# A change to a kernel

A Trainium2 kernel in raw Bass. Each change is traced through the code before it is run; then its result is given, and at the end why.

## The inputs

From the reference program:

~~~python
kernel_name = 'mk_flamingo_gated_d4_seqx_r4_4b5ea9'
~~~

The reference program's inputs, by name, type and shape:

~~~text
x: float32 [4, 512, 256]
ctx_1024: float32 [4, 64, 256]
mask_BxS_ff1: float32 [4, 512]
mask_BxS2_ik0: int32 [4, 64]
g_xattn: float32 [4]
g_ffn: float32 [4]
L0_xattn_Wf: float32 [256, 256]
L0_xattn_Wh: float32 [256, 256]
L0_xattn_b_att: float32 [256]
L0_xattn_v: float32 [256]
L0_xattn_W_ih0: float32 [1024, 512]
L0_xattn_W_hh0: float32 [1024, 256]
L0_xattn_b_ih0: float32 [1024]
L0_xattn_b_hh0: float32 [1024]
L0_xattn_W_ih1: float32 [1024, 256]
L0_xattn_W_hh1: float32 [1024, 256]
L0_xattn_b_ih1: float32 [1024]
L0_xattn_b_hh1: float32 [1024]
L0_ffn_w1: float32 [8, 256, 1024]
L0_ffn_b1: float32 [8, 1024]
L0_ffn_w2: float32 [8, 1024, 256]
L0_ffn_b2: float32 [8, 256]
L0_ffn_wr: float32 [256, 8]
L0_ffn_br: float32 [8]
L1_xattn_Wq_c: float32 [256, 256]
L1_xattn_bq_c: float32 [256]
L1_xattn_Wk_s: float32 [256, 256]
L1_xattn_bk_s: float32 [256]
L1_xattn_Wv_s: float32 [256, 256]
L1_xattn_bv_s: float32 [256]
L1_xattn_Wq_s: float32 [256, 256]
L1_xattn_bq_s: float32 [256]
L1_xattn_Wk_c: float32 [256, 256]
L1_xattn_bk_c: float32 [256]
L1_xattn_Wv_c: float32 [256, 256]
L1_xattn_bv_c: float32 [256]
L1_xattn_Wg: float32 [256, 512]
L1_xattn_bg: float32 [256]
L1_ffn_router_w: float32 [256, 8]
L1_ffn_w1: float32 [8, 256, 512]
L1_ffn_w3: float32 [8, 256, 512]
L1_ffn_w2: float32 [8, 512, 256]
L2_xattn_Ws: float32 [256, 256]
L2_xattn_W: float32 [256, 256]
L2_xattn_w: float32 [256, 1]
L2_xattn_b: float32 [1, 256]
L2_xattn_Wcw: float32 [1, 256]
L2_xattn_bcw: float32 [1]
L2_xattn_Wcb: float32 [1, 256]
L2_xattn_bcb: float32 [1]
L2_ffn_Wr: float32 [256, 8]
L2_ffn_br: float32 [8]
L2_ffn_W1: float32 [8, 256, 1024]
L2_ffn_b1: float32 [8, 1024]
L2_ffn_W2: float32 [8, 1024, 256]
L2_ffn_b2: float32 [8, 256]
L3_xattn_Wq: float32 [1024, 256]
L3_xattn_Wk: float32 [1024, 256]
L3_xattn_Wv: float32 [1024, 256]
L3_xattn_Wo: float32 [256, 1024]
L3_xattn_bo: float32 [256]
L3_ffn_rhs: float32 [256, 256]
~~~

## The kernel

This version passes the check below. Parts that the changes do not touch are left out, as marked.

~~~python
from contextlib import ExitStack
import concourse.bass as bass
from concourse import mybir
from concourse.alu_op_type import AluOpType as ALU
F32, BF16, F16, I32 = mybir.dt.float32, mybir.dt.bfloat16, mybir.dt.float16, mybir.dt.int32
ACT = mybir.ActivationFunctionType
AX = mybir.AxisListType
P = 128
B, S, C, D = 4, 512, 64, 256
N = B * S
K = D // P
E = 8
FW = 1024
# ... lines 14 to 16 left out
NG = 4 * D // P
QT = S // P
EPS = 1e-5
# ... lines 20 to 25 stand in the diff
WIDTH = dict(b_att=K, v=K, b_ih0=NG, b_hh0=NG, b_ih1=NG, b_hh1=NG, f0_b1=E * FW // P, f0_b2=E * K, f0_br=E,
             f2_b1=E * FW // P, f2_b2=E * K, f2_br=E, bq_c=K, bk_s=K, bv_s=K, bq_s=K, bk_c=K, bv_c=K, bg=K,
             ab=K, aw=K, wcw=K, wcb=K, bcw=1, bcb=1, bo=K, gx=4, gf=4)
VCOL, at = {}, 0
for name in VECS:
    VCOL[name] = at
    at += WIDTH[name]
NVEC = at
CONSTS = dict(ident=P, ones=P, mean=P, diag_b=B, before=E * E, upto=E * E, interp=S)
# ... lines 35 to 39 left out
class Line:
    def __init__(self, sem, steps):
        self.sem, self.n = sem, len(steps)
        self.pos = {s: i + 1 for i, s in enumerate(steps)}
        assert len(self.pos) == self.n
    def after(self, step, it=0):
        return self.sem, it * self.n + (self.pos[step] + 1)
    def before(self, it):
        return self.sem, it * self.n + 1
def build(nc, dram, out):
    ctx = ExitStack()
    with ctx:
        def sb(name, shape, dt=F32):
            return ctx.enter_context(nc.sbuf_tensor(name, shape, dt))
        def sem(name):
            return ctx.enter_context(nc.semaphore(name))
        def line(name, *steps):
            every_line[name.rsplit("_", 1)[1]].append(Line(sem(name), steps))
            return every_line[name.rsplit("_", 1)[1]][-1]
# ... lines 59 to 62 left out
        xT = sb("xT", [P, K, N])
        nT = sb("nT", [P, K, N])
        big = sb("big", [P, 2, 8192])
        wbuf = sb("wbuf", [P, 2, 4096])
        hist_h = sb("hist_h", [P, K, B, S + 1])
        hist_s = sb("hist_s", [P, K, B, S + 1])
        nb = sb("nb", [P, K, S])
        sq = sb("sq", [P, K, S])
        rstd = sb("rstd", [P, S])
        cst = sb("cst", [P, NCONST])
        vec = sb("vec", [P, NVEC])
# ... lines 74 to 79 stand in the diff
        def v_(name, i=0, n=1):
            return vec[:, VCOL[name] + i:VCOL[name] + i + n]
        ident, ones, mean_w = const("ident"), const("ones"), const("mean")
        def cols(t, off, shape, dt=F32):
            n = 1
            for s in shape:
                n *= s
            words = n * (2 if dt in (BF16, F16) else 4) // 4
            a = t[:, off:off + words]
            if dt != F32:
                a = a.bitcast(dt)
            if len(shape) == 2:
                a = a.rearrange("p (a b) -> p a b", a=shape[0])
            elif len(shape) == 3:
                a = a.rearrange("p (a b c) -> p a b c", a=shape[0], b=shape[1])
            return a
# ... lines 96 to 99 left out
        bigA, bigB, wflat = big[:, 0, :], big[:, 1, :], flat(wbuf)
        fh, fs, fn = flat(hist_h), flat(hist_s), flat(nT)
# ... lines 102 to 105 left out
        LN_PE, LN_ACT, LN_DVE = ("mean", "var"), ("squared", "std"), ("centered", "var_eps", "rstd", "normed")
        def ln_pe(pe, L, it, c):
# ... lines 108 to 110 left out
            pe.wait_ge(*L["act"].after("squared", it))
# ... lines 112 to 114 left out
        def ln_act(act, L, it):
            act.wait_ge(*L["dve"].after("centered", it))
            nc.scalar.activation(sq[:, :, :], nb[:, :, :], ACT.Square).then_inc(L["act"].sem, 1)
            act.wait_ge(*L["dve"].after("var_eps", it))
            nc.scalar.activation(rstd[:, :], rstd[:, :], ACT.Sqrt).then_inc(L["act"].sem, 1)
        def ln_dve(dve, L, it, c):
# ... lines 121 to 125 left out
            dve.wait_ge(*L["act"].after("std", it))
            nc.vector.reciprocal(rstd[:, :], rstd[:, :]).then_inc(L["dve"].sem, 1)
            dve.wait_ge(*L["dve"].after("rstd", it))
            nc.vector.tensor_tensor(nb[:, :, :], nb[:, :, :], over(rstd[:, :], K), ALU.mult).then_inc(L["dve"].sem, 1)
        def lines(name, **steps):
            return {e: line(f"{name}_{e}", *steps[e]) for e in steps}
        def finished(eng, L, iters=1):
            for e in L:
                eng.wait_ge(*L[e].before(iters))
# ... lines 135 to 142 left out
        whh = cols(wflat, 0, (2, K, 4 * D), F16)
        gat = cols(wflat, 2048, (2, 2, 4 * D), F16)
        wh = cols(wflat, 4096, (2, K, D), F16)
# ... lines 146 to 148 left out
        SLOT = {g: n for n, g in enumerate(sum(GROUPS.values(), ()))}
# ... lines 150 to 153 left out
        hp = sb("hp", [P, K, 2 * B], F16)
        def setup_sp(sp):
            sp.dma_start(vec[:, :], dram["vec"]).then_inc(in_small, 16)
# ... lines 157 to 159 left out
            sp.dma_start(xT[:, :, :], dram["xT"]).then_inc(in_x, 16)
            for dst, n in ((w_f, "w_f"), (w_at32, "w_at"), (w_x, "w_x"), (w_hh32, "w_hh"), (w_h32, "w_h")):
                sp.dma_start(dst, dram[n]).then_inc(in_rec, 16)
# ... lines 163 to 169 stand in the diff
            for a in range(K):
                for k in range(K):
                    i = nc.tensor.matmul(bank[a][:, 0:B * C], w_f[:, k, a * P:(a + 1) * P], ctxT[:, k, :],
# ... lines 173 to 180 left out
        def setup_act(act):
            act.wait_ge(in_small, 32)
            nc.scalar.activation(tgx[:, :], v_("gx", 0, 4), ACT.Tanh).then_inc(SU["act"].sem, 1)
            nc.scalar.activation(tgf[:, :], v_("gf", 0, 4), ACT.Tanh).then_inc(SU["act"].sem, 1)
            for a in range(K):
                act.wait_ge(*SU["pe"].after(f"fproj{a}"))
                nc.scalar.activation(fproj[:, a, :], bank[a][:, 0:B * C], ACT.Identity,
                                     bias=v_("b_att", a)).then_inc(SU["act"].sem, 1)
            for j in range(2):
                for u in range(2):
                    act.wait_ge(*SU["pe"].after(f"g{2 * j + u}"))
                    src, dst = bank[2 + 2 * j + u], g32[:, j, u * 512:(u + 1) * 512]
# ... lines 193 to 198 left out
        def setup_dve(dve):
            L = SU["dve"]
            dve.wait_ge(in_small, 32)
            nc.vector.tensor_tensor(b0[:, :], v_("b_ih0", 0, NG), v_("b_hh0", 0, NG), ALU.add).then_inc(L.sem, 1)
            nc.vector.tensor_tensor(b1[:, :], v_("b_ih1", 0, NG), v_("b_hh1", 0, NG), ALU.add).then_inc(L.sem, 1)
            nc.vector.tensor_copy(vrep[:, :, :], bcast(v_("v", 0, K), 32)).then_inc(L.sem, 1)
# ... lines 205 to 216 left out
            for n, src, dst in (("whh", w_hh32, whh), ("wh", w_h32, wh), ("gat", g32, gat)):
                if n == "gat":
                    dve.wait_ge(*SU["act"].after("g3"))
                else:
                    dve.wait_ge(*L.after("half_h"))
                nc.vector.tensor_copy(dst[:, 0], src).then_inc(L.sem, 1)
                dve.wait_ge(*L.after(f"{n}0"))
                nc.vector.tensor_tensor(src, src, dst[:, 0], ALU.subtract).then_inc(L.sem, 1)
# ... lines 225 to 230 stand in the diff
            pe.wait_ge(in_x, 16)
            pe.wait_ge(in_small, 32)
            finished(pe, {"act": SU["act"]})
            with pe.Fori(0, B) as c:
                pe.wait_ge(*XP["act"].before(c))
                pe.wait_ge(*XP["dve"].before(c))
# ... lines 237 to 245 left out
        def xproj_act(act):
            act.wait_ge(*SU["dve"].after("done"))
            with act.Fori(0, B) as c:
                ln_act(act, XP, c)
                for g in range(NG):
                    act.wait_ge(*XP["pe"].after(f"g{g}", c))
                    src, scale = bank[2 + g % 4][:, :], GS if g in (4, 5) else GS / 2
                    nc.scalar.activation(xp_hi[:, SLOT[g], bass.ds(c, 1), :].rearrange("p a s -> p (a s)"), src,
                                         ACT.Identity, bias=b0[:, g:g + 1], scale=scale).then_inc(XP["act"].sem, 1)
                    if g >= 2:
                        act.wait_ge(*XP["dve"].after(f"lo{g - 2}", c))
                    else:
                        act.wait_ge(*XP["pe"].after("var", c))
                    nc.scalar.activation(sq[:, g % 2, :], src, ACT.Identity, bias=b0[:, g:g + 1],
                                         scale=scale).then_inc(XP["act"].sem, 1)
        def xproj_dve(dve):
            dve.wait_ge(in_x, 16)
            with dve.Fori(0, B) as c:
                dve.wait_ge(*XP["pe"].before(c))
                ln_dve(dve, XP, c, c)
                for g in range(NG):
                    dve.wait_ge(*XP["act"].after(f"x{g}", c))
                    hi, lo = (t[:, SLOT[g], bass.ds(c, 1), :].rearrange("p a s -> p (a s)") for t in (xp_hi, xp_lo))
# ... lines 269 to 288 left out
        R = lines("rec", pool=("xp", "hist_h", "hist_s"), pe=("query0", "query1", "scores", "gates_f", "gates_ig", "gates_o"),
# ... lines 290 to 303 left out
        def rec_pe(pe):
# ... lines 305 to 307 left out
            with pe.Fori(0, S) as t:
                for lo in range(2):
                    pe.wait_ge(*R["dve"].after("h_lo" if lo else "h_hi", t))
                    for a in range(K):
                        pairs = [(k, part) for k in range(K) for part in range(2 - lo)]
# ... lines 313 to 367 left out
        def rec_act(act):
            nc.scalar.preload_act_table(ACT.Exp)
            with act.Fori(0, S) as t:
# ... lines 371 to 376 left out
                for u, (name, dst) in enumerate((("f", t_f), ("ig", t_ig), ("o", t_o))):
                    act.wait_ge(*R["pe"].after(f"gates_{name}", t))
                    n = len(GROUPS[name])
                    nc.scalar.activation(dst[:, :, :].rearrange("p g b -> p (g b)"), bank[3 + u][:, 0:n * B], ACT.Tanh,
                                         scale=1 / GS).then_inc(R["act"].sem, 1)
# ... lines 382 to 431 left out
        L2 = lines("lstm2", pe=tuple(f"g{g}" for g in range(NG)), act=(*(f"t{g}" for g in range(NG)), "tanh_c"),
# ... lines 433 to 453 left out
        def lstm2_act(act):
            rec_finished(act)
            with act.Fori(0, B) as c:
                act.wait_ge(*L2["dve"].before(c))
                for g in range(NG):
                    act.wait_ge(*L2["pe"].after(f"g{g}", c))
                    nc.scalar.activation(t2[:, g, :], bank[g % 4][:, :], ACT.Tanh, bias=b1[:, g:g + 1],
                                         scale=1.0 if g in (4, 5) else 0.5).then_inc(L2["act"].sem, 1)
                act.wait_ge(*L2["dve"].after("c", c))
                nc.scalar.activation(tc2, fc2, ACT.Tanh, scale=0.5).then_inc(L2["act"].sem, 1)
        def lstm2_dve(dve):
# ... lines 465 to 471 left out
            with dve.Fori(0, B) as c:
                s0 = hist_s[:, :, bass.ds(c, 1), 1:S + 1].rearrange("p k a s -> p k (a s)")
                dve.wait_ge(*L2["act"].after("t7", c))
                nc.vector.scalar_tensor_tensor(fc2, t2[:, 2:4, :], 1.0, s0, ALU.add, ALU.mult).then_inc(L2["dve"].sem, 1)
                nc.vector.scalar_tensor_tensor(ig2, t2[:, 0:2, :], 1.0, t2[:, 4:6, :], ALU.add,
                                               ALU.mult).then_inc(L2["dve"].sem, 1)
                dve.wait_ge(*L2["dve"].after("ig", c))
                nc.vector.scalar_tensor_tensor(fc2, fc2, 0.5, ig2, ALU.mult, ALU.add).then_inc(L2["dve"].sem, 1)
                dve.wait_ge(*L2["act"].after("tanh_c", c))
                nc.vector.scalar_tensor_tensor(ig2, t2[:, 6:8, :], 1.0, tc2, ALU.add, ALU.mult).then_inc(L2["dve"].sem, 1)
                dve.wait_ge(*L2["dve"].after("h", c))
                for k in range(K):
                    xs = xT[:, k, bass.ds(c * S, S)]
                    nc.vector.scalar_tensor_tensor(xs, ig2[:, k, :], tgh[:, 0:1], xs, ALU.mult,
                                                   ALU.add).then_inc(L2["dve"].sem, 1)
        wr = sb("wr", [P, K, E])
        T = N // P
# ... lines 489 to 491 left out
        m0, m1 = sb("m0", [P, T, E]), sb("m1", [P, T, E])
        r0, r1 = sb("r0", [P, T]), sb("r1", [P, T])
# ... lines 494 to 500 stand in the diff
        pair0, pair1 = cols(bigA, 2048, (T, E * E)), cols(bigA, 3072, (T, E * E))
        fo = sb("fo", [P, K, S])
        RANKED = ("gt", "equal", "tie", "pairs", "rank")
        SOFTMAX = ("max", "shift", "sum", "rsum", "probs")
        BEST2 = ("first", "second", "p1", "p2", "s1", "s2")
        ROUTE = [(*SOFTMAX, *RANKED, *BEST2, "s12", "rs12", "share", "gates"),
                 (*RANKED, *BEST2, "diff", "denom", "w1", "w2", "g1", "g2", "gates"),
                 (*SOFTMAX, *RANKED, "cum_in", "cum", "low", "first", "keep", "gates")]
# ... lines 509 to 531 stand in the diff
            def route_sp(sp):
                finished(sp, prev, prev_iters)
                sp.dma_start(wr[:, :, :], dram[f"f{n}_wr"]).then_inc(in_wr, 16)
                for half in range(2):
                    load_weights(sp, half, half)
                sp.wait_ge(*RT["act"].after("gT3"))
                sp.dma_start(gate_dram[n], gT).then_inc(out_gate, 16)
                sp.wait_ge(out_gate, 16 * (n + 1))
                for half in range(2):
                    load_gates(sp, half, half)
# ... lines 542 to 552 stand in the diff
                with pe.Fori(0, B) as c:
                    pe.wait_ge(*LR["dve"].before(c))
                    ln_pe(pe, LR, c, c)
                    pe.wait_ge(*LR["dve"].after("normed", c))
                    for q in range(QT):
                        for k in range(K):
                            i = nc.tensor.matmul(bank[2][:, q * E:(q + 1) * E], nb[:, k, q * P:(q + 1) * P], wr[:, k, :],
                                                 start=k == 0, stop=k == K - 1)
                    i.then_inc(LR["pe"].sem, 1)
# ... lines 562 to 566 left out
            def route_act(act):
# ... lines 568 to 579 left out
                    nc.scalar.activation(gT[:, b * S:(b + 1) * S], bank[3 + b][0:E, :], ACT.Copy).then_inc(RT["act"].sem, 1)
            def route_dve(dve):
                finished(dve, prev, prev_iters)
# ... lines 583 to 589 stand in the diff
                    if n == 1:
                        i = nc.vector.tensor_copy(dst, src)
                    else:
                        i = nc.vector.tensor_tensor(dst, src, over(v_(f"f{n}_br", 0, E), QT), ALU.add)
                    i.then_inc(LR["dve"].sem, 1)
                dve.wait_ge(*LR["dve"].before(B))
                L = RT["dve"]
                rank_by = lg
                if n != 1:
                    nc.vector.tensor_reduce(r0[:, :], lg[:, :, :], AX.X, ALU.max).then_inc(L.sem, 1)
                    dve.wait_ge(*L.after("max"))
                    nc.vector.tensor_tensor(lg[:, :, :], lg[:, :, :], bcast(r0[:, :], E), ALU.subtract).then_inc(L.sem, 1)
                    dve.wait_ge(*RT["act"].after("exp"))
                    nc.vector.tensor_reduce(r0[:, :], gates[:, :, :], AX.X, ALU.add).then_inc(L.sem, 1)
# ... lines 604 to 620 left out
                dve.wait_ge(*L.after("pairs"))
                nc.vector.tensor_reduce(rank[:, :, :], p0, AX.X, ALU.add).then_inc(L.sem, 1)
                dve.wait_ge(*L.after("rank"))
                if n == 2:
                    nc.vector.tensor_tensor(p0, p0, j_of, ALU.mult).then_inc(L.sem, 1)
                    dve.wait_ge(*L.after("cum_in"))
                    nc.vector.tensor_reduce(m0[:, :, :], p0, AX.X, ALU.add).then_inc(L.sem, 1)
# ... lines 628 to 641 left out
                nc.vector.tensor_reduce(r0[:, :], pair0[:, :, 0:E], AX.X, ALU.add).then_inc(L.sem, 1)
                nc.vector.tensor_reduce(r1[:, :], pair1[:, :, 0:E], AX.X, ALU.add).then_inc(L.sem, 1)
# ... lines 644 to 653 left out
                nc.vector.tensor_tensor(r1[:, :], r1[:, :], r0[:, :], ALU.subtract).then_inc(L.sem, 1)
# ... lines 655 to 659 left out
                nc.vector.tensor_tensor(r1[:, :], r1[:, :], r0[:, :], ALU.mult).then_inc(L.sem, 1)
                dve.wait_ge(*L.after("w2"))
                nc.vector.tensor_tensor(m0[:, :, :], m0[:, :, :], bcast(r0[:, :], E), ALU.mult).then_inc(L.sem, 1)
# ... lines 663 to 699 stand in the diff
                with act.Fori(0, E) as ex_:
# ... lines 701 to 747 stand in the diff
        w_g = cols(bigB, 3072, (2 * K, D))
        ctxb = sb("ctxb", [P, K, 2 * C])
        qcT, kcT = cols(bigA, 0, (K, S)), cols(bigA, 1024, (K, S))
        c2s, s2c = cols(bigA, 2048, (K, S)), cols(bigA, 3072, (K, S))
        vc = cols(bigA, 4096, (QT, D))
        gate1, mix = cols(bigA, 5120, (K, S)), cols(bigA, 6144, (K, S))
        ksT, qsT = cols(fh, 0, (K, C)), cols(fh, 128, (K, C))
        vs = fh[0:C, 256:512]
        s1 = cols(fh, 512, (QT, C))
        s2 = fh[0:C, 1024:1536]
        s1T = fh[0:C, 1536:2048]
# ... lines 759 to 886 left out
        def x1_dve(dve):
            L = X1["dve"]
            finished(dve, F0, E * B)
            nc.vector.tensor_scalar(bgh[:, :], v_("bg", 0, K), 0.5, None, ALU.mult).then_inc(X1C.sem, 1)
            nc.vector.tensor_scalar(tg1h[:, :], tgx[:, 1:2], 0.5, None, ALU.mult).then_inc(X1C.sem, 1)
            with dve.Fori(0, B) as c:
                dve.wait_ge(*X1["pe"].before(c))
                nc.vector.tensor_copy(ctxb[:, :, 0:C], ctxT[:, :, bass.ds(c * C, C)]).then_inc(L.sem, 1)
# ... lines 895 to 897 left out
                nc.vector.tensor_reduce(mx1[:, :], sc, AX.X, ALU.max).then_inc(L.sem, 1)
                dve.wait_ge(*X1["pe"].after("s2", c))
                nc.vector.tensor_reduce(mx2[0:C, :], bank[4][0:C, :], AX.X, ALU.max).then_inc(L.sem, 1)
                dve.wait_ge(*L.after("mx2", c))
                nc.vector.tensor_scalar(mx2[0:C, :], mx2[0:C, :], -SC1, None, ALU.mult).then_inc(L.sem, 1)
                nc.vector.tensor_tensor(s1, sc, bcast(mx1[:, :], C), ALU.subtract).then_inc(L.sem, 1)
                dve.wait_ge(*X1["act"].after("e1", c))
                nc.vector.tensor_reduce(sum1[:, :], s1, AX.X, ALU.add).then_inc(L.sem, 1)
# ... lines 906 to 920 left out
                nc.vector.tensor_tensor(mix, c2s, s2c, ALU.subtract).then_inc(L.sem, 1)
# ... lines 922 to 924 left out
                dve.wait_ge(*L.after("prod", c))
                nc.vector.scalar_tensor_tensor(mix, s2c, 2.0, mix, ALU.mult, ALU.add).then_inc(L.sem, 1)
                dve.wait_ge(*L.after("mix", c))
# ... lines 928 to 934 stand in the diff
        mask_i = cols(bigB, 1024, (1, B * C))[:, 0, :].bitcast(I32)
        mask = bigB[:, 1280:1536]
# ... lines 937 to 941 left out
        h2 = [cols(bigA, i * 1024, (K, S)) for i in range(NH2)]
        r2 = cols(bigA, 4096, (NR2, S))
        rhoT = bigA[0:C, 5632:6144]
        rho = cols(bigA, 6144, (QT, C))
# ... lines 946 to 949 left out
        ws = sb("ws", [P, 2, QT])
# ... lines 951 to 961 left out
        def x2_pe(pe):
            finished(pe, F1, E * B)
            pe.wait_ge(in_x2, 48)
            pe.wait_ge(*X2S["dve"].before(1))
# ... lines 966 to 1000 left out
        def x2_act(act):
# ... lines 1002 to 1011 left out
            with act.Fori(0, B) as c:
                ln_act(act, X2, c)
                act.wait_ge(*X2["pe"].after("feat1", c))
                for t in range(C):
                    if t >= NH2:
                        act.wait_ge(*X2["dve"].after(f"r{t - NH2}", c))
                    for a in range(K):
                        i = nc.scalar.activation(h2[t % NH2][:, a, :], bank[2 + a][:, :], ACT.Tanh,
                                                 bias=txtT[:, a, bass.ds(c * C + t, 1)])
# ... lines 1021 to 1028 left out
        def x2_dve(dve):
# ... lines 1030 to 1043 left out
            with dve.Fori(0, B) as c:
# ... lines 1045 to 1059 left out
                nc.vector.tensor_tensor(rho, bank[5][:, 0:QT * C].rearrange("p (q n) -> p q n", q=QT),
                                        over(mask[:, bass.ds(c * C, C)], QT), ALU.add).then_inc(L.sem, 1)
                dve.wait_ge(*L.after("masked", c))
                nc.vector.tensor_reduce(mx1[:, :], rho, AX.X, ALU.max).then_inc(L.sem, 1)
                dve.wait_ge(*L.after("mx", c))
                nc.vector.tensor_tensor(rho, rho, bcast(mx1[:, :], C), ALU.subtract).then_inc(L.sem, 1)
                dve.wait_ge(*X2["act"].after("exp", c))
                nc.vector.tensor_reduce(sum1[:, :], rho, AX.X, ALU.add).then_inc(L.sem, 1)
                dve.wait_ge(*L.after("sum", c))
                nc.vector.reciprocal(sum1[:, :], sum1[:, :]).then_inc(L.sem, 1)
                for m, (w, s_) in enumerate((("ew", "sw"), ("eb", "sb"))):
                    if m:
                        dve.wait_ge(*L.after("sw", c))
                    nc.vector.tensor_tensor(eu, rho, over(u2[:, m, bass.ds(c * C, C)], QT), ALU.mult).then_inc(L.sem, 1)
                    dve.wait_ge(*L.after(w, c))
                    nc.vector.tensor_reduce(ws[:, m, :], eu, AX.X, ALU.add).then_inc(L.sem, 1)
                dve.wait_ge(*L.after("sb", c))
                nc.vector.tensor_tensor(ws[:, 0, :], ws[:, 0, :], sum1[:, :], ALU.mult).then_inc(L.sem, 1)
                nc.vector.tensor_tensor(ws[:, 1, :], ws[:, 1, :], sum1[:, :], ALU.mult).then_inc(L.sem, 1)
                dve.wait_ge(*X2["act"].after("bs", c))
                for m in range(2):
                    for q in range(QT):
                        i = nc.vector.tensor_scalar(diag[:, m, q * P:(q + 1) * P], ident, ws[:, m, q:q + 1], None, ALU.mult)
                i.then_inc(L.sem, 1)
                dve.wait_ge(*X2["pe"].after("bc0", c))
                nc.vector.tensor_tensor(y2, nb[:, :, :], over(bank[6][:, :], K), ALU.mult).then_inc(L.sem, 1)
                dve.wait_ge(*X2["pe"].after("bc1", c))
                dve.wait_ge(*L.after("scaled", c))
                nc.vector.tensor_tensor(y2, y2, over(bank[7][:, :], K), ALU.add).then_inc(L.sem, 1)
                dve.wait_ge(*L.after("moved", c))
# ... lines 1090 to 1096 stand in the diff
        w_q3, w_k3, w_v3 = (cols(bigB, 2048 * i, (K, INNER)) for i in range(3))
        w_o3 = cols(bigB, 6144, (HP, D))
        q3, p3T = cols(bigA, 0, (HP, S)), cols(bigA, 4096, (HP, S))
        o3 = cols(fh, 0, (HP, S))
        kbd = cols(fs, 0, (HP, 2 * C))
        vbd = cols(fs, 1024, (HP, 2 * DH))
        p3 = cols(fs, 2048, (HEADS, C))
# ... lines 1104 to 1106 left out
        X3 = lines("x3", pe=(*LN_PE, "k", "v", *(f"q{i}" for i in range(HP)),
# ... lines 1108 to 1113 left out
        def x3_load(sp):
            finished(sp, X2, B)
            for dst, n in ((w_q3, "x3_wq"), (w_k3, "x3_wk"), (w_v3, "x3_wv"), (w_o3, "x3_wo")):
                sp.dma_start(dst, dram[n]).then_inc(in_x3, 16)
        def x3_pe(pe):
# ... lines 1119 to 1121 left out
            with pe.Fori(0, B) as c:
                pe.wait_ge(*X3["dve"].before(c))
# ... lines 1124 to 1206 left out
        def x3_dve(dve):
# ... lines 1208 to 1211 left out
            with dve.Fori(0, B) as c:
# ... lines 1213 to 1237 left out
                for k in range(K):
                    dve.wait_ge(*X3["act"].after(f"y{k}", c))
                    xs = xT[:, k, bass.ds(c * S, S)]
# ... lines 1241 to 1391 left out
        def _(pe):
# ... lines 1393 to 1398 left out
            f0_pe(pe)
            x1_pe(pe)
            f1_route_pe(pe)
            f1_pe(pe)
            x2_pe(pe)
            f2_route_pe(pe)
            f2_pe(pe)
            x3_pe(pe)
            f3_pe(pe)
        @block.gpsimd
# ... lines 1409 to 1414 stand in the diff
            setup_act(act)
            xproj_act(act)
            rec_act(act)
            lstm2_act(act)
            f0_route_act(act)
            f0_act(act)
            x1_act(act)
            f1_route_act(act)
            f1_act(act)
# ... lines 1424 to 1453 left out
def pack(inp):
    import numpy as np
    arr = {k: np.asarray(v) for k, v in inp.items()}
    def col(a):
# ... lines 1458 to 1460 left out
    x0, x1, x2, x3 = (f"L{i}_xattn_" for i in range(4))
# ... lines 1462 to 1472 left out
    vec = np.ascontiguousarray(np.concatenate([vecs[n] for n in VECS], axis=1))
# ... lines 1474 to 1477 left out
    before, upto = ((j < i).astype(np.float32).reshape(1, -1), (j <= i).astype(np.float32).reshape(1, -1))
    pos = np.clip((np.arange(S) + 0.5) * (C / S) - 0.5, 0.0, C - 1)
    lo = np.floor(pos).astype(int)
    hi = np.minimum(lo + 1, C - 1)
# ... lines 1482 to 1493 left out
    return dict(
        vec=vec, cst=cst, ctxT=feature_major(ctx), ctxTq=feature_major(ctxq), xT=feature_major(arr["x"].reshape(N, D)),
# ... lines 1496 to 1520 left out
~~~

## The check

Each version is built for the chip and then run in the instruction-level simulator with its race detector on. The run must end, and the outputs must be finite and agree with the reference within bounds. A version can fail by a data race, a semaphore race, a deadlock, NaN or inf, wrong values, a read of memory that it has not written, or a refusal by the build. The simulator fills memory that was never written with NaN and refuses most reads of bytes that still belong to an earlier tile.

## Change 1, to the kernel above

~~~diff
--- before.py
+++ after.py
@@ -20,6 +20,7 @@
 ROUND = 1.5 * 2.0 ** 23
 NEG = 1e30
 HS = 16.0
+WS = 64.0
 GS = 256.0
 VECS = ["b_att", "v", "b_ih0", "b_hh0", "b_ih1", "b_hh1", "f0_b1", "f0_b2", "f0_br", "f2_b1", "f2_b2", "f2_br",
         "bq_c", "bk_s", "bv_s", "bq_s", "bk_c", "bv_c", "bg", "ab", "aw", "wcw", "wcb", "bcw", "bcb", "bo", "gx", "gf"]
@@ -74,6 +75,8 @@
         ctxT = sb("ctxT", [P, K, B * C])
         tgx = sb("tgx", [P, 4])
         tgf = sb("tgf", [P, 4])
+        tgf_w = sb("tgf_w", [P, 4])
+        ws_col = sb("ws_col", [P, 1])
         bank = [ctx.enter_context(nc.psum_tensor(f"bank{i}", [P, 512], F32)) for i in range(8)]
         def const(name):
             return cst[:, CCOL[name]:CCOL[name] + CONSTS[name]]
@@ -163,7 +166,7 @@
         SU = lines("setup", pe=("fproj0", "fproj1", "g0", "g1", "g2", "g3"),
                    act=("tgx", "tgf", "fproj0", "fproj1", "g0", "g1", "g2", "g3"),
                    dve=("b0", "b1", "vrep", "zero_h", "ident16", "b0_ifo", "b0_g", "b0_o", "b1_half", "b1_half2", "half_hh",
-                        "half_h", *(f"{w}{i}" for w in ("whh", "wh", "gat") for i in range(3)), "zero_h_t", "done"))
+                        "half_h", *(f"{w}{i}" for w in ("whh", "wh", "gat") for i in range(3)), "zero_h_t", "tgf_w", "b2_0", "b2_2", "ws", "done"))
         def setup_pe(pe):
             pe.wait_ge(in_ctx, 32)
             pe.wait_ge(in_rec, 80)
@@ -225,6 +228,11 @@
                 dve.wait_ge(*L.after(f"{n}1"))
                 nc.vector.tensor_copy(dst[:, 1], src).then_inc(L.sem, 1)
             nc.vector.memset(h_t[:, :, :], 0.0).then_inc(L.sem, 1)
+            nc.vector.tensor_scalar(tgf_w[:, :], tgf[:, :], 1 / WS, None, ALU.mult).then_inc(L.sem, 1)
+            for n in (0, 2):
+                nc.vector.tensor_scalar(v_(f"f{n}_b2", 0, E * K), v_(f"f{n}_b2", 0, E * K), WS, None,
+                                        ALU.mult).then_inc(L.sem, 1)
+            nc.vector.memset(ws_col[:, :], WS).then_inc(L.sem, 1)
             nc.vector.memset(s_t[:, :, :], 0.0).then_inc(L.sem, 1)
         XP = lines("xproj", pe=(*LN_PE, *(f"g{g}" for g in range(NG))), act=(*LN_ACT, *(f"{u}{g}" for g in range(NG) for u in ("hi", "x"))), dve=(*LN_DVE, *(f"lo{g}" for g in range(NG))))
         def xproj_pe(pe):
@@ -494,7 +502,8 @@
         in_wr, in_w, in_gate, out_gate = sem("in_wr"), [sem("in_w0"), sem("in_w1")], [sem("in_gate0"), sem("in_gate1")], \
             sem("out_gate")
         gate_dram = [nc.dram_tensor(f"gates_of_layer{i}", (E, N), F32, kind="Internal").ap() for i in range(3)]
-        hid = cols(bigA, 0, (FW // P, S))
+        n16 = [cols(fn, u * N, (K, N), F16) for u in range(2)]
+        hid16 = cols(bigA, 0, (2, FW // P, S), F16)
         silu = cols(bigA, 2048, (FW1 // P, S))
         gate_bc = [bigA[:, 4096:6144], bigA[:, 6144:8192]]
         gT = bigA[0:E, 0:N]
@@ -509,23 +518,28 @@
         def expert_layer(n, prev, prev_iters):
             F = FW1 if n == 1 else FW
             FT = F // P
-            LR = lines(f"ln{n}", pe=(*LN_PE, "logits"), act=LN_ACT, dve=(*LN_DVE, "logits", "stored"))
+            LR = lines(f"ln{n}", pe=(*LN_PE, "logits"), act=LN_ACT, dve=(*LN_DVE, "n_hi", "n_lo", "logits"))
             RT = lines(f"route{n}", pe=("gT0", "gT1", "gT2", "gT3"), act=("exp", "gT0", "gT1", "gT2", "gT3"),
                        dve=ROUTE[n])
-            XL = lines(f"experts{n}",
-                       pe=(*(f"{u}{f}" for f in range(FT) for u in (("gate", "up") if n == 1 else ("up",))), "out0", "out1"),
-                       act=tuple(f"act{f}" for f in range(FT)),
-                       dve=(*((f"hid{f}" for f in range(FT)) if n == 1 else ()), "gated0", "gated1", "x0", "x1"))
+            X = f"experts{n}"
+            XL = dict(up=line(f"{X}_up_pe", *(f"{u}{f}" for f in range(FT) for u in (("gate", "up") if n == 1 else ("up",)))),
+                      out=line(f"{X}_out_pe", "out0", "out1"),
+                      act=line(f"{X}_act", *(f"{u}{f}" for f in range(FT) for u in (("silu",) if n == 1 else ("hi", "h")))),
+                      hid=line(f"{X}_hid_dve", *(f"{u}{f}" for f in range(FT)
+                                                 for u in (("h", "hi", "lo") if n == 1 else ("lo",)))),
+                      add=line(f"{X}_add_dve", "gated0", "gated1", "x0", "x1"))
+            SPLIT = line(f"{X}_split_pool", "hi", "scaled", "lo")
             names = ("f1_w1", "f1_w3", "f1_w2") if n == 1 else (f"f{n}_w1", f"f{n}_w2")
             w_base = 16 * (E // 2) * sum(3 if i == 1 else 2 for i in range(n))
             g_base = 16 * (E // 2) * n
-            def weights(half):
-                o = wbuf[:, half, :]
-                if n == 1:
-                    return cols(o, 0, (K, F)), cols(o, K * F, (K, F)), cols(o, 2 * K * F, (FT, D))
-                return cols(o, 0, (K, F)), cols(o, K * F, (FT, D))
+            WN = (3 if n == 1 else 2) * K * F
+            w16 = [cols(t, 0, (2, WN), F16) for t in (fh, fs)]
+            def weights(o):
+                up = [o[:, m * K * F:(m + 1) * K * F].rearrange("p (k f) -> p k f", k=K) for m in range(WN // (K * F) - 1)]
+                d = o[:, WN - FT * D:WN].rearrange("p (f d) -> p f d", f=FT)
+                return [*up, d]
             def load_weights(sp, e, half):
-                for dst, nm in zip(weights(half), names):
+                for dst, nm in zip(weights(wbuf[:, half, :]), names):
                     sp.dma_start(dst, dram[nm][bass.ds(e, 1)].rearrange("a p k f -> p (a k) f")).then_inc(in_w[half], 16)
             def load_gates(sp, e, half):
                 sp.dma_start(gate_bc[half], gate_dram[n][bass.ds(e, 1), :].to_broadcast([P, N])).then_inc(in_gate[half], 16)
@@ -542,11 +556,27 @@
             def experts_sp(sp):
                 with sp.Fori(1, E // 2) as ep:
                     for half in range(2):
-                        done = (ep * 2 + half - 1) * B
-                        sp.wait_ge(*XL["pe"].before(done))
-                        load_weights(sp, ep * 2 + half, half)
-                        sp.wait_ge(*XL["dve"].before(done))
-                        load_gates(sp, ep * 2 + half, half)
+                        e = ep * 2 + half
+                        sp.wait_ge(*SPLIT.before(e - 1))
+                        load_weights(sp, e, half)
+                        sp.wait_ge(*XL["add"].before((e - 1) * B))
+                        load_gates(sp, e, half)
+            def experts_pool(pool):
+                finished(pool, prev, prev_iters)
+                def split(ep, half):
+                    pool.wait_ge(in_w[half], (ep + 1) * 16 * len(names) + w_base)
+                    w32, hi, lo = wbuf[:, half, 0:WN], w16[half][:, 0, :], w16[half][:, 1, :]
+                    ws = ws_col[:, :].to_broadcast([P, WN])
+                    nc.gpsimd.tensor_tensor(hi, w32, ws, ALU.mult).then_inc(SPLIT.sem, 1)
+                    nc.gpsimd.tensor_tensor(w32, w32, ws, ALU.mult).then_inc(SPLIT.sem, 1)
+                    pool.wait_ge(*SPLIT.after("scaled", ep * 2 + half))
+                    nc.gpsimd.tensor_tensor(lo, w32, hi, ALU.subtract).then_inc(SPLIT.sem, 1)
+                for half in range(2):
+                    split(0, half)
+                with pool.Fori(1, E // 2) as ep:
+                    for half in range(2):
+                        pool.wait_ge(*XL["out"].before((ep * 2 + half - 1) * B))
+                        split(ep, half)
             def route_pe(pe):
                 finished(pe, prev, prev_iters)
                 pe.wait_ge(in_wr, 16 * (n + 1))
@@ -583,7 +613,10 @@
                 with dve.Fori(0, B) as c:
                     ln_dve(dve, LR, c, c)
                     dve.wait_ge(*LR["dve"].after("normed", c))
-                    nc.vector.tensor_copy(nT[:, :, bass.ds(c * S, S)], nb[:, :, :]).then_inc(LR["dve"].sem, 1)
+                    n_hi, n_lo = (t[:, :, bass.ds(c * S, S)] for t in n16)
+                    nc.vector.tensor_copy(n_hi, nb[:, :, :]).then_inc(LR["dve"].sem, 1)
+                    dve.wait_ge(*LR["dve"].after("n_hi", c))
+                    nc.vector.tensor_tensor(n_lo, nb[:, :, :], n_hi, ALU.subtract).then_inc(LR["dve"].sem, 1)
                     dve.wait_ge(*LR["pe"].after("logits", c))
                     dst = lg[:, bass.ds(c * QT, QT), :]
                     src = bank[2][:, 0:QT * E].rearrange("p (q e) -> p q e", e=E)
@@ -663,37 +696,54 @@
                 nc.vector.tensor_tensor(m1[:, :, :], m1[:, :, :], bcast(r1[:, :], E), ALU.mult).then_inc(L.sem, 1)
                 dve.wait_ge(*L.after("g2"))
                 nc.vector.tensor_tensor(gates[:, :, :], m0[:, :, :], m1[:, :, :], ALU.add).then_inc(L.sem, 1)
+            PARTS = ((0, 0), (1, 0), (0, 1))
+            UP_BANKS = 2 if n == 1 else 4
             def experts_pe(pe):
                 pe.wait_ge(*RT["act"].after("gT3"))
                 pe.wait_ge(*LR["dve"].before(B))
-                outs = [bank[6], bank[7]]
-                def up(f, half, c, it):
-                    r = [nT[:, k, bass.ds(c * S, S)] for k in range(K)]
-                    for m in range(2 if n == 1 else 1):
-                        ps = bank[2 * m + f % 2] if n == 1 else bank[f % 3]
-                        for k in range(K):
-                            i = nc.tensor.matmul(ps[:, :], weights(half)[m][:, k, f * P:(f + 1) * P], r[k],
-                                                 start=k == 0, stop=k == K - 1)
-                        i.then_inc(XL["pe"].sem, 1)
+                w = [[weights(w16[half][:, part, :]) for part in range(2)] for half in range(2)]
+                def up(f, half, c):
+                    for m in range(len(w[half][0]) - 1):
+                        pairs = [(k, *p) for k in range(K) for p in PARTS]
+                        for j, (k, wp, np_) in enumerate(pairs):
+                            i = nc.tensor.matmul(bank[m * UP_BANKS + f % UP_BANKS][:, :], w[half][wp][m][:, k, f * P:(f + 1) * P],
+                                                 n16[np_][:, k, bass.ds(c * S, S)], start=j == 0, stop=j == len(pairs) - 1)
+                        i.then_inc(XL["up"].sem, 1)
                 def down(f, half, it):
                     if f == 0:
-                        pe.wait_ge(*XL["dve"].before(it))
-                    pe.wait_ge(*(XL["dve"].after(f"hid{f}", it) if n == 1 else XL["act"].after(f"act{f}", it)))
+                        pe.wait_ge(*XL["add"].before(it))
+                    pe.wait_ge(*XL["hid"].after(f"lo{f}", it))
                     for h in range(K):
-                        i = nc.tensor.matmul(outs[h][:, :], weights(half)[-1][:, f, h * P:(h + 1) * P], hid[:, f, :],
-                                             start=f == 0, stop=f == FT - 1)
+                        for wp, hp_ in PARTS:
+                            i = nc.tensor.matmul(bank[6 + h][:, :], w[half][wp][-1][:, f, h * P:(h + 1) * P], hid16[:, hp_, f, :],
+                                                 start=f == 0 and wp + hp_ == 0, stop=f == FT - 1 and hp_ == 1)
                         if f == FT - 1:
-                            i.then_inc(XL["pe"].sem, 1)
-                with pe.Fori(0, E // 2) as ep:
+                            i.then_inc(XL["out"].sem, 1)
+                def chunk(it, half, c, next_half, next_c):
+                    for f in range(2, FT + 2):
+                        if n == 1:
+                            pe.wait_ge(*XL["hid"].after(f"hi{f - 2}", it))
+                        if f < FT:
+                            up(f, half, c)
+                        elif next_half is not None:
+                            up(f - FT, next_half, next_c)
+                        down(f - 2, half, it)
+                def pair(ep, last):
                     for half in range(2):
-                        with pe.Fori(0, B) as c:
-                            pe.wait_ge(in_w[half], (ep + 1) * 16 * len(names) + w_base)
-                            it = (ep * 2 + half) * B + c
-                            up(0, half, c, it)
-                            for f in range(1, FT):
-                                up(f, half, c, it)
-                                down(f - 1, half, it)
-                            down(FT - 1, half, it)
+                        e = ep * 2 + half
+                        with pe.Fori(0, B - 1) as c:
+                            chunk(e * B + c, half, c, half, c + 1)
+                        if last and half == 1:
+                            chunk(e * B + B - 1, half, B - 1, None, None)
+                        else:
+                            pe.wait_ge(*SPLIT.after("lo", e + 1))
+                            chunk(e * B + B - 1, half, B - 1, 1 - half, 0)
+                pe.wait_ge(*SPLIT.after("lo", 0))
+                for f in range(2):
+                    up(f, 0, 0)
+                with pe.Fori(0, E // 2 - 1) as ep:
+                    pair(ep, False)
+                pair(E // 2 - 1, True)
             def experts_act(act):
                 act.wait_ge(out_gate, 16 * (n + 1))
                 act.wait_ge(*RT["dve"].before(1))
@@ -701,47 +751,72 @@
                     with act.Fori(0, B) as c:
                         it = ex_ * B + c
                         for f in range(FT):
+                            ps = bank[f % UP_BANKS][:, :]
                             if n == 1:
-                                act.wait_ge(*XL["pe"].after(f"gate{f}", it))
-                                i = nc.scalar.activation(silu[:, f, :], bank[f % 2][:, :], ACT.Silu)
-                            else:
-                                act.wait_ge(*XL["pe"].after(f"up{f}", it))
-                                col = VCOL[f"f{n}_b1"] + f
-                                i = nc.scalar.activation(hid[:, f, :], bank[f % 3][:, :], ACT.Gelu if n == 0 else ACT.Relu,
-                                                         bias=vec[:, bass.ds(ex_ * FT + col, 1)])
-                            i.then_inc(XL["act"].sem, 1)
+                                act.wait_ge(*XL["up"].after(f"gate{f}", it))
+                                nc.scalar.activation(silu[:, f, :], ps, ACT.Silu, scale=1 / WS).then_inc(XL["act"].sem, 1)
+                                continue
+                            act.wait_ge(*XL["up"].after(f"up{f}", it))
+                            func, col = ACT.Gelu if n == 0 else ACT.Relu, VCOL[f"f{n}_b1"] + f
+                            def bias():
+                                return vec[:, bass.ds(ex_ * FT + col, 1)]
+                            nc.scalar.activation(hid16[:, 0, f, :], ps, func, bias=bias(), scale=1 / WS).then_inc(XL["act"].sem, 1)
+                            act.wait_ge(*(XL["hid"].after(f"lo{f - 2}", it) if f >= 2 else XL["hid"].before(it)))
+                            nc.scalar.activation(sq[:, f % 2, :], ps, func, bias=bias(), scale=1 / WS).then_inc(XL["act"].sem, 1)
             def experts_dve(dve):
                 dve.wait_ge(out_gate, 16 * (n + 1))
-                with dve.Fori(0, E // 2) as ep:
+                def low(f, it):
+                    hi, lo, h = hid16[:, 0, f, :], hid16[:, 1, f, :], sq[:, f % 2, :]
+                    if n == 1:
+                        dve.wait_ge(*XL["act"].after(f"silu{f}", it))
+                        dve.wait_ge(*XL["up"].after(f"up{f}", it))
+                        for dst in (h, hi):
+                            nc.vector.scalar_tensor_tensor(dst, bank[UP_BANKS + f % UP_BANKS][:, :], 1 / WS, silu[:, f, :],
+                                                           ALU.mult, ALU.mult).then_inc(XL["hid"].sem, 1)
+                        dve.wait_ge(*XL["hid"].after(f"hi{f}", it))
+                    else:
+                        dve.wait_ge(*XL["act"].after(f"h{f}", it))
+                    nc.vector.tensor_tensor(lo, h, hi, ALU.subtract).then_inc(XL["hid"].sem, 1)
+                def add(ep, half, c):
+                    dve.wait_ge(in_gate[half], (ep + 1) * 16 + g_base)
+                    ex_ = ep * 2 + half
+                    it = ex_ * B + c
+                    g = gate_bc[half][:, bass.ds(c * S, S)]
+                    for h in range(K):
+                        dve.wait_ge(*XL["out"].after(f"out{h}", it))
+                        if n == 1:
+                            i = nc.vector.tensor_tensor(fo[:, h, :], bank[6 + h][:, :], g, ALU.mult)
+                        else:
+                            col = VCOL[f"f{n}_b2"] + h
+                            i = nc.vector.scalar_tensor_tensor(fo[:, h, :], bank[6 + h][:, :],
+                                                               vec[:, bass.ds(ex_ * K + col, 1)], g, ALU.add, ALU.mult)
+                        i.then_inc(XL["add"].sem, 1)
+                    for h in range(K):
+                        dve.wait_ge(*XL["add"].after(f"gated{h}", it))
+                        xs = xT[:, h, bass.ds(c * S, S)]
+                        nc.vector.scalar_tensor_tensor(xs, fo[:, h, :], tgf_w[:, n:n + 1], xs, ALU.mult,
+                                                       ALU.add).then_inc(XL["add"].sem, 1)
+                def chunk(ep, half, c, last):
+                    it = (ep * 2 + half) * B + c
+                    for f in range(2, FT):
+                        low(f, it)
+                    if not last:
+                        for f in range(2):
+                            low(f, it + 1)
+                    add(ep, half, c)
+                for f in range(2):
+                    low(f, 0)
+                with dve.Fori(0, E // 2 - 1) as ep:
                     for half in range(2):
                         with dve.Fori(0, B) as c:
-                            dve.wait_ge(in_gate[half], (ep + 1) * 16 + g_base)
-                            ex_ = ep * 2 + half
-                            it = ex_ * B + c
-                            if n == 1:
-                                for f in range(FT):
-                                    dve.wait_ge(*XL["pe"].after(f"up{f}", it))
-                                    dve.wait_ge(*XL["act"].after(f"act{f}", it))
-                                    nc.vector.tensor_tensor(hid[:, f, :], silu[:, f, :], bank[2 + f % 2][:, :],
-                                                            ALU.mult).then_inc(XL["dve"].sem, 1)
-                            g = gate_bc[half][:, bass.ds(c * S, S)]
-                            for h in range(K):
-                                dve.wait_ge(*XL["pe"].after(f"out{h}", it))
-                                if n == 1:
-                                    i = nc.vector.tensor_tensor(fo[:, h, :], bank[6 + h][:, :], g, ALU.mult)
-                                else:
-                                    col = VCOL[f"f{n}_b2"] + h
-                                    i = nc.vector.scalar_tensor_tensor(fo[:, h, :], bank[6 + h][:, :],
-                                                                       vec[:, bass.ds(ex_ * K + col, 1)], g,
-                                                                       ALU.add, ALU.mult)
-                                i.then_inc(XL["dve"].sem, 1)
-                            for h in range(K):
-                                dve.wait_ge(*XL["dve"].after(f"gated{h}", it))
-                                xs = xT[:, h, bass.ds(c * S, S)]
-                                nc.vector.scalar_tensor_tensor(xs, fo[:, h, :], tgf[:, n:n + 1], xs, ALU.mult,
-                                                               ALU.add).then_inc(XL["dve"].sem, 1)
-            return XL, route_sp, experts_sp, route_pe, experts_pe, route_act, experts_act, route_dve, experts_dve
-        F0, f0_route_sp, f0_sp, f0_route_pe, f0_pe, f0_route_act, f0_act, f0_route_dve, f0_dve = expert_layer(0, L2, B)
+                            chunk(ep, half, c, False)
+                with dve.Fori(0, B) as c:
+                    chunk(E // 2 - 1, 0, c, False)
+                with dve.Fori(0, B - 1) as c:
+                    chunk(E // 2 - 1, 1, c, False)
+                chunk(E // 2 - 1, 1, B - 1, True)
+            return XL, route_sp, experts_sp, route_pe, experts_pe, route_act, experts_act, route_dve, experts_dve, experts_pool
+        F0, f0_route_sp, f0_sp, f0_route_pe, f0_pe, f0_route_act, f0_act, f0_route_dve, f0_dve, f0_pool = expert_layer(0, L2, B)
         in_x1 = sem("in_x1")
         w_x1 = cols(bigB, 0, (6, K, D))
         WQC, WKS, WVS, WQS, WKC, WVC = range(6)
@@ -928,7 +1003,7 @@
                 for k in range(K):
                     xs = xT[:, k, bass.ds(c * S, S)]
                     nc.vector.scalar_tensor_tensor(xs, mix[:, k, :], tg1h[:, 0:1], xs, ALU.mult, ALU.add).then_inc(L.sem, 1)
-        F1, f1_route_sp, f1_sp, f1_route_pe, f1_pe, f1_route_act, f1_act, f1_route_dve, f1_dve = \
+        F1, f1_route_sp, f1_sp, f1_route_pe, f1_pe, f1_route_act, f1_act, f1_route_dve, f1_dve, f1_pool = \
             expert_layer(1, X1, B)
         in_x2 = sem("in_x2")
         w_s, w_w = cols(bigB, 0, (K, D)), cols(bigB, 512, (K, D))
@@ -1090,7 +1165,7 @@
                 for k in range(K):
                     xs = xT[:, k, bass.ds(c * S, S)]
                     nc.vector.scalar_tensor_tensor(xs, y2[:, k, :], tgx[:, 2:3], xs, ALU.mult, ALU.add).then_inc(L.sem, 1)
-        F2, f2_route_sp, f2_sp, f2_route_pe, f2_pe, f2_route_act, f2_act, f2_route_dve, f2_dve = \
+        F2, f2_route_sp, f2_sp, f2_route_pe, f2_pe, f2_route_act, f2_act, f2_route_dve, f2_dve, f2_pool = \
             expert_layer(2, X2, B)
         in_x3 = sem("in_x3")
         HP = HEADS // 2
@@ -1409,6 +1484,9 @@
         def _(pool):
             opened(pool, "pool")
             rec_pool(pool)
+            f0_pool(pool)
+            f1_pool(pool)
+            f2_pool(pool)
         @block.scalar
         def _(act):
             opened(act, "act")
~~~

### Trace

1. The hunks in order.
   - WS = 64.
   - SBUF `tgf_w`, `ws_col`.
   - The setup dve line gains "tgf_w", "b2_0", "b2_2", "ws", with four DVE writes.
   - `hid` becomes `hid16` in bigA; `n16` lies in nT.
   - LR dve steps become "n_hi", "n_lo", "logits".
   - XL splits into up/out/act/hid/add, and a pool line SPLIT is added.
   - `w16` lies in hist_h and hist_s.
   - `experts_sp` waits on SPLIT and add.
   - `experts_pool` is new.
   - The route DVE writes two F16 halves.
   - PE runs two `up` steps ahead of `down`; ACT and DVE follow.
   - The pool block calls three pool functions.

2. Setup order. The step list is zero_h_t, tgf_w, b2_0, b2_2, ws, done. The code order is the h_t memset, tgf_w, two b2 scalings, the ws_col memset, the s_t memset. Six steps meet six increments. `tgf` comes from ACT step "tgf". DVE has already waited for `SU["act"].after("g3")`, a later step of that line, so this closes. `vec` was loaded before the `in_small` wait of 32.

3. Sizes. `n16[u]` takes K*N/2 = 2048 words at u*2048, and fn holds 4096. `w16` takes 2*WN/2 = WN words, at most 4096, and fh holds 2*4*513 = 4104. `hid16` takes 2*8*512/2 = 4096 words, bigA 0 to 4095, just below gate_bc at 4096. All fit.

4. Do the pool operands stand? `tensor_tensor` on GpSimd touches only SBUF: wbuf, ws_col and w16. ws_col is written in setup, and `finished(pool, prev, ...)` comes much later. The multiply writing `hi` and the one rescaling w32 both read the same view of w32, and the second rewrites it in place. The subtraction waits for "scaled". For e = 2, w16[0] is rewritten after `XL["out"].before(1*B)`, so expert 0 is finished with it. For e = 7 the wait is out of 6*B, covering expert 5, the last user of half 1. This holds.

5. Raw weight reuse. SP loads expert e into wbuf[half] after `SPLIT.before(e - 1)`, which is e-1 finished splits, so split e-2 is done. The value in `in_w[half]` is (ep+1)*16*len(names)+w_base, the same total as the loads. Gates wait for add of (e-1)*B. This closes.

6. PSUM banks, n = 0, FT = 8. `up(f)` reuses bank f%4, last read for f-4. Before it PE ran `down(f - 3)`, which waited for lo{f-3}, hence act h{f-3}, hence both reads of f-4. Closed. For n = 1 the gate uses banks 0 and 1, and up uses 2 and 3. `pe.wait_ge(*XL["hid"].after(f"hi{f - 2}", it))` implies that silu f-2 and both DVE reads are done. Closed as well.

7. hid16 reuse for n = 0. ACT writes hi0 of trip 1 after up0 of trip 1, which PE issued at f = 8, after down(0) to down(5) of trip 0. The Trainium skill's TensorE page says matmuls complete in program order, so the reads of hi0 and lo0 are over. For `sq[:, f % 2]`, ACT waits for lo{f-2}, or for `XL["hid"].before(it)` when f < 2. No overlap is left open there.

8. What shares bigA in layer 1? `silu = cols(bigA, 2048, (FW1 // P, S))` was not moved. silu[f] covers words 2048+512f to 2048+512f+511. hid16 has shape (2, 8, 512) F16 with FW // P = 8, so each part is 2048 words. hid16[1, f] therefore starts at 2048+256f. The low halves lie inside silu. The FW1 line is left out, but silu ending by gate_bc at 4096 bounds FT at 4. With FT = 4: lo0 is 2048-2303 and lo1 is 2304-2559, both in silu0; lo2 is 2560-2815 and lo3 is 2816-3071, both in silu1.

9. Is that overlap ordered within trip 0? `low(0)` reads silu0 for h and hi, waits for hi0, then writes lo0 over silu0. `low(1)` writes lo1 there later still. lo2 and lo3 go over silu1 after hi1. Inside one trip the sharing works.

10. Next, the step from trip 0 to trip 1 with FT = 4. PE's chunk runs as follows.
    - f=2: up2, down0.
    - f=3: up3, down1.
    - f=4: wait hi2, up0 of trip 1, down2.
    - f=5: wait hi3, up1 of trip 1, down3.

    silu0 of trip 1 waits for gate0 of trip 1, issued after down0 and down1, so lo0 and lo1 are no longer read. That part is safe.

11. silu1 of trip 1 waits only for `XL["up"].after("gate1", 1)`. ACT in the n = 1 branch has no other wait: `continue` skips the hid wait. gate1 of trip 1 is issued before down3 of trip 0, and down3 reads lo3 at 2816-3071. So ACT writes 2560-3071 while PE's read of lo3 is still to come, ordered by nothing. DVE's lo3 write is also unordered: before up1 PE waited for hi3, not lo3, so the ACT write and the DVE write of the same bytes may cross. down3's own wait for lo3 does not hold ACT.

12. Does a smaller FW1 save it? With FT = 3, up1 of the next trip precedes down2, and lo2 at 2560 lies in silu1. With FT = 2, up0 of the next trip precedes down0, and lo0 lies in silu0. FT = 1 does not fit the two-step lookahead. The conflict stands for every width that the lookahead and the bigA layout allow.

13. Other new accesses. The `xT` updates, which read `fo`, wait for gated{h}. The next `down(0)` waits for `XL["add"].before(it)`. PE crossing to the next expert waits for SPLIT "lo" of e+1. The down scale agrees: b2 times 64, tgf divided by 64. No cycle shows: DVE runs low(0) and low(1) of the next trip before add, PE issues those up steps before down2 and down3, and those need only lo2 and lo3.

14. Weighing. Layer 0 and setup come out ordered. In layer 1, ACT's silu1 write of the next trip meets lo3, which DVE writes and PE reads with no ordering. It recurs in every trip that has a successor. Wrong values would follow, but the detector should name the unordered access first. The forecast is a data race in SBUF.

Verdict before the run: it fails with a data race (chance of passing: 4 in 100).

### Result

The version produced NaN or inf.

~~~text
NonfiniteError: big has 1070 nan elements, 1.6326904296875%
~~~

## Trying a fix

Steps 8 to 11 found it. The 1070 NaNs at 1.63% mean 65536 elements, one 128 by 512 tile of `big`; random low fp32 halves read as F16 give about 1/64 NaN. So `silu` overwrote live lows. `hid16` must end before word 2048.

~~~diff
--- before.py
+++ after.py
@@ -504,5 +504,4 @@
         gate_dram = [nc.dram_tensor(f"gates_of_layer{i}", (E, N), F32, kind="Internal").ap() for i in range(3)]
         n16 = [cols(fn, u * N, (K, N), F16) for u in range(2)]
-        hid16 = cols(bigA, 0, (2, FW // P, S), F16)
         silu = cols(bigA, 2048, (FW1 // P, S))
         gate_bc = [bigA[:, 4096:6144], bigA[:, 6144:8192]]
@@ -519,4 +518,5 @@
             F = FW1 if n == 1 else FW
             FT = F // P
+            hid16 = cols(bigA, 0, (2, FT, S), F16)
             LR = lines(f"ln{n}", pe=(*LN_PE, "logits"), act=LN_ACT, dve=(*LN_DVE, "n_hi", "n_lo", "logits"))
             RT = lines(f"route{n}", pe=("gT0", "gT1", "gT2", "gT3"), act=("exp", "gT0", "gT1", "gT2", "gT3"),
~~~

With the likely FT of 4 in layer 1, both parts of `hid16` take words 0 to 2047 and `silu` keeps 2048 to 4095, so no ACT write meets a low half. Layers 0 and 2 keep their 4096 words. No wait or count changes, and `gT` in the same words is already in DRAM by the `out_gate` wait. What remains is a fault in layer 1 or 2 that the NaN hid; the printed waits show none. Chance of passing: 88 in 100.

The patched version passed the check.

The pass confirms the layer 1 layout as sized by `FT` and shows no second fault; the patched version was not run on a chip. The patch cures the fault, adds no wait and gives up no overlap or part of the change. `FT` of 4 was a guess at a left-out line. "`hid16` must end before word 2048" is too strong: moving `silu` to free words elsewhere would also serve. The share 1/64 is of all the tile's elements; of the low halves alone it is about 1/32.

## Why change 1 failed

Two views may share words only where every later write is ordered after the earlier view's last use of those words, and nothing orders ACT's write after PE's read. Before the change, layer 1's `hid` used only its first tiles, which with four tiles end at word 2048, where `silu` starts. A chip would likely be harmed: by the Trainium skill's ScalarE and TensorE timings, the write of silu1 takes about 613 ns, while eight warm 512-column matmuls of about 216 ns precede the first low read.

The trace in hindsight. Steps 8 to 11 found the right bytes and the right missing order. Step 14 went wrong: "Wrong values would follow, but the detector should name the unordered access first." It put the race report before the finite check and did not ask whether the overwritten values stay finite.

The types printed in the lines of step 8 showed otherwise. `silu` is fp32 and `hid16` is F16, so about one low mantissa half-word in 32 reads as NaN or inf. Six up1 matmuls and two of `down3` lie between gate1 and the first `lo3` read, which likely leaves enough time for ACT's write. The NaN could thus be met as early as the first trip with a successor.

Step 3's "All fit" compared `hid16` only with `gate_bc`; step 8 made up for that. Step 11's DVE write of `lo3` against silu1 is the same overlap, gone from the patched version.

To carry over. When a view's type, parts or offsets change, recompute its words for each layer against every other view of that buffer, above all where an offset comes from a shared width, and check the reuse across trips once the loop runs ahead. Where the two views differ in type, reinterpret the overwritten bytes before choosing between a race and NaN.
